# Pipelined cross-attention, sign-weight FFN, second attention and low-rank routed layer

A Trainium2 kernel in raw Bass, and a series of changes to it. Each change is traced through the code, then its result is given.

After a setup block that prepares the weights, the kernel runs one software pipeline over the batches. In trip `k` it prepares batch `k`, attends for batch `k-1` and runs the rest of the chain for batch `k-2`, with the flags `prepare`, `attend` and `chain` switching off the missing parts in the first and last trips. Each engine runs its own `body`, and ordering between engines comes from counting semaphores whose targets `nth(per, b, n)` computes as `per` counts per batch. In the attend part the scalar engine writes `prob[s % 2]` for eight steps `s`, the vector engine sums the steps into `p_sum`, and the tensor engine weighs the values in `acc` and forms the denominators in `scores[1]`. The two one-bank PSUM buffers `shared[0]` and `shared[1]`, and SBUF buffers such as `xnT`, are reused many times within one trip.

## The inputs

The reference program's inputs, by name, type and shape:

~~~text
x: float32 [32, 128, 1024]
ctx_4096: float32 [32, 128, 1024]
L0_xattn_Wq: float32 [64, 128]
L0_xattn_bq: float32 [64]
L0_xattn_Wk: float32 [64, 128]
L0_xattn_bk: float32 [64]
L0_xattn_Wv: float32 [128, 128]
L0_xattn_bv: float32 [128]
L0_ffn_weight: float32 [1024, 1024]
L0_ffn_bias: float32 [1024]
L0_ffn_gate_w: float32 [8, 1024]
L0_ffn_in_channel_scale: float32 [8, 1024]
L0_ffn_out_channel_scale: float32 [8, 1024]
L1_xattn_Wq: float32 [1024, 1024]
L1_xattn_bq: float32 [1024]
L1_xattn_Wk: float32 [1024, 1024]
L1_xattn_bk: float32 [1024]
L1_ffn_A: float32 [8, 16, 1024]
L1_ffn_B: float32 [8, 1024, 16]
L1_ffn_Wr: float32 [8, 1024]
L1_ffn_br: float32 [8]
~~~

## The kernel

This version passes the check below. Parts that the changes do not touch are left out, as marked.

~~~python
from contextlib import ExitStack
import concourse.bass as bass
from concourse import mybir
F32 = mybir.dt.float32
F32R = mybir.dt.float32r
ALU = mybir.AluOpType
ACT = mybir.ActivationFunctionType
AX_X = mybir.AxisListType.X
P = 128
HALF = 512
EPS = 1e-5
class Steps:
    def __init__(self, sem, per):
        self.sem, self.per = sem, per
    def begin(self, b):
        self.base, self.n = b * self.per, 0
    def chain(self, engine, instruction):
        self.n += 1
        instruction.then_inc(self.sem, 1)
        engine.wait_ge(self.sem, self.base + self.n)
    def end(self):
        assert self.n == self.per, (self.n, self.per)
def build(nc, x, ctx_, wq0, bq0, wk0, bk0, wv0, bv0, w_ffn, b_ffn, gate, ics, ocs,
          wq1, bq1, wk1, bk1, a1, b1, wr1, br1, out):
    NB, S, D = x.shape
    DQK = wq0.shape[0]
    E = gate.shape[0]
    R = a1.shape[1]
    HR = E * R
    T = D // P
    SCALE1 = float(D) ** -0.5
    LORA = 2.0 * E
    TS = T // 2
    assert S == P and HR == P and 2 * DQK == P and D == 2 * HALF
    top = ExitStack()
    with top:
        def sb(name, shape, dt=F32, stack=top):
            return stack.enter_context(nc.sbuf_tensor(name, shape, dt))
        def sem(name, stack=top):
            return stack.enter_context(nc.semaphore(name))
        ident = sb("ident", [P, P])
        ones = sb("ones", [P, T])
        minus_half = sb("minus_half", [P, 1])
        wqkT = sb("wqkT", [P, P])
        wvT = sb("wvT", [P, P])
        bqk_col = sb("bqk_col", [P, 1])
        bv_col = sb("bv_col", [P, 1])
        signT = sb("signT", [P, T, D], F32R)
        gateT = sb("gateT", [P, T, 32])
        fold = sb("fold", [P, E])
        ics3 = sb("ics3", [96, D], F32R)
        ocs3 = sb("ocs3", [96, D], F32R)
        bias_rows = sb("bias_rows", [P, D])
        with ExitStack() as before:
# ... lines 55 to 63 left out
        SLOTS = 8
        m_ring = sb("m_ring", [P, SLOTS, HALF], F32R)
        m_low = nc.dram_tensor("m_low", [2 * T, P, HALF], F32, kind="Internal").ap()
# ... lines 67 to 73 left out
        with ExitStack() as tmp:
# ... lines 75 to 88 left out
            def of_tile(ft, of_split, of_whole):
                return of_split[:, ft, :, :] if ft < TS else of_whole[:, ft - TS, :, :]
# ... lines 91 to 98 left out
            bank = [tmp.enter_context(nc.psum_tensor(f"setup{i}", [P, HALF], F32)) for i in range(8)]
# ... lines 100 to 123 left out
            def low_stage(ft, cols):
                return m_lo_last[:, ft, cols] if ft < TS else m_hi[:, ft - TS, cols]
# ... lines 126 to 132 left out
            with nc.Block() as block:
                @block.sync
                def _(sp):
# ... lines 136 to 144 left out
                    for n, (kind, i) in enumerate(groups):
                        if kind == "m":
                            ft, h = f_order[i // 2], i % 2
                            sp.wait_ge(copied, sum(g[0] != "sign" for g in groups[:n + 1]))
                            sp.dma_start(m_low[h * T + ft],
                                         low_stage(ft, slice(h * HALF, (h + 1) * HALF)).bitcast(F32)).then_inc(m_stored[ft], 16)
                    for ft in range(T):
                        sp.wait_ge(m_stored[ft], 2 * 16)
                @block.gpsimd
                def _(pool):
                    nc.gpsimd.memset(ident[:, :], 0.0).then_inc(ident_made, 1)
                    pool.wait_ge(ident_made, 1)
                    nc.gpsimd.affine_select(out=ident[:, :], in_=ident[:, :], compare_op=ALU.not_equal, fill=1.0,
                                            base=0, pattern=[[-1, P]], channel_multiplier=1).then_inc(ident_made, 1)
                    nc.gpsimd.memset(ones[:, :], 1.0).then_inc(ones_made, 1)
                    nc.gpsimd.memset(minus_half[:, :], -0.5)
                    nc.gpsimd.memset(gateT[:, :, :], 0.0).then_inc(fold_made, 1)
# ... lines 162 to 167 left out
                def _(act):
                    act.dma_start(a_nat[:, :, :].rearrange("p t d -> p (t d)"),
                                  a1.rearrange("h r d -> (h r) d")).then_inc(low_in, 16)
                    for h in range(E):
                        act.dma_start(b_nat[:, :, h * R:(h + 1) * R],
                                      b1[h].rearrange("(t p) r -> p t r", p=P)).then_inc(low_in, 16)
                    act.dma_start(bq1_col[:, :], bq1.rearrange("(t p) -> p t", p=P), allow_slow_non_contiguous=True).then_inc(bias_in, 16)
                    act.dma_start(bk1_col[:, :], bk1.rearrange("(t p) -> p t", p=P), allow_slow_non_contiguous=True).then_inc(bias_in, 16)
                    n_small = 0
                    for dst, src in (
# ... lines 178 to 203 left out
                def _(dve):
                    def split_keys(n):
                        nat, lo = of_tile(f_order[n], wk_nat_split, wk_nat_whole), of_tile(f_order[n], wk_lo_split, wk_lo_whole)
                        dve.wait_ge(wk_in[n], 16)
                        nc.vector.tensor_copy(wk_hi[n % 2][:, :, :], nat).then_inc(wk_hi_made, 1)
                        dve.wait_ge(wk_hi_made, n + 1)
                        nc.vector.tensor_tensor(lo, nat, wk_hi[n % 2][:, :, :].bitcast(F32), ALU.subtract).then_inc(wk_lo_made, 1)
# ... lines 211 to 218 left out
                    for n, (kind, i) in enumerate(groups):
                        if kind == "sign":
                            continue
                        if (kind, i) == ("m", 0):
                            dve.wait_ge(bias_in, 2 * 16)
                            dve.wait_ge(zeroed, 4)
                            for parts, first, full in ((bq_parts, bq_first, bq1_col), (bk_parts, bk_first, bk1_col)):
                                nc.vector.tensor_copy(parts[:, :, 0], full[:, :]).then_inc(bias_split, 1)
                                nc.vector.tensor_copy(first[:, :, 0], full[:, :]).then_inc(bias_split, 1)
                            dve.wait_ge(bias_split, 4)
                            for parts, full in ((bq_parts, bq1_col), (bk_parts, bk1_col)):
# ... lines 230 to 280 left out
                def _(pe):
                    mm = nc.tensor.matmul
                    pe.wait_ge(ident_made, 2)
                    for n, (kind, i) in enumerate(groups):
                        if n >= 8:
                            by_act = groups[n - 8][0] == "sign"
                            pe.wait_ge(signed if by_act else copied,
                                       sum((g[0] == "sign") == by_act for g in groups[:n - 7]))
                        s = bank[n % 8]
# ... lines 290 to 361 left out
        neg_max = sb("neg_max", [P, T])
        prob = [sb(f"prob{i}", [P, D]) for i in range(2)]
        p_hi = [sb(f"p_hi{i}", [P, D], F32R) for i in range(2)]
        p_lo = [sb(f"p_lo{i}", [P, D], F32R) for i in range(2)]
        p_sum = sb("p_sum", [P, D])
        x1 = sb("x1", [P, D])
        kw = x1
        kwT = sb("kwT", [P, T, P])
        den_inv = sb("den_inv", [P, T])
        den_rows = prob[0]
        unread = prob[1]
        res = sb("res", [P, D])
        xnT = sb("xnT", [P, T, P])
        oscale = sb("oscale", [P, D])
        c_val = sb("c_val", [P, D])
        stat = [sb(f"stat{i}", [P, 12]) for i in range(4)]
        mean_var = [sb(f"mean_var{i}", [P, 2]) for i in range(4)]
        neg_mean = [sb(f"neg_mean{i}", [P, 1]) for i in range(4)]
        var_eps = [sb(f"var_eps{i}", [P, 1]) for i in range(4)]
        rstd = [sb(f"rstd{i}", [P, 1]) for i in range(4)]
        shift = [sb(f"shift{i}", [P, 1]) for i in range(4)]
        logit = sb("logit", [P, E])
        r_max = [sb(f"r_max{i}", [P, 1]) for i in range(3)]
        r_bias = sb("r_bias", [P, 1])
        r_exp = [sb(f"r_exp{i}", [P, E]) for i in range(2)]
        r_sum = [sb(f"r_sum{i}", [P, 1]) for i in range(3)]
        r_inv = [sb(f"r_inv{i}", [P, 1]) for i in range(3)]
        route = sb("route", [P, E])
        route3 = sb("route3", [P, 96], F32R)
        route3T = sb("route3T", [96, P], F32R)
        key_sum = sb("key_sum", [P, 1])
        key_col = sb("key_col", [P, 1])
        xn_1 = xn_3 = p_sum
        xn_2 = oscale
        result = oscale
        attn = sb("attn", [P, P])
        gate_parts = attn
        attnT = sb("attnT", [P, P])
        low = sb("low", [P, HR])
        lowT_hi = sb("lowT_hi", [P, P], F32R)
        lowT_lo = sb("lowT_lo", [P, P], F32R)
        def psum(name, shape):
            return top.enter_context(nc.psum_tensor(name, shape, F32))
        scores = [psum(f"scores{i}", [P, D]) for i in range(2)]
        acc = psum("acc", [P, D])
        shared = [psum(f"shared{i}", [P, HALF]) for i in range(2)]
        const_made = sem("const_made")
        c_loaded = sem("c_loaded")
        xn_loaded = sem("xn_loaded")
        x1_loaded = sem("x1_loaded")
        val_loaded = sem("val_loaded")
# ... lines 413 to 415 left out
        normed = [sem(f"normed{i}") for i in range(4)]
        cT_done = sem("cT_done")
        qk_done = sem("qk_done")
        doubled = sem("doubled")
        v_done = sem("v_done")
        maxscores_done = sem("maxscores_done")
        kw_unit_done = sem("kw_unit_done")
        m_loaded = [sem(f"m_loaded{i}") for i in range(SLOTS)]
        max_turned = sem("max_turned")
        scores_done = sem("scores_done")
        pv_done = sem("pv_done")
        den_done = sem("den_done")
        den_turned = sem("den_turned")
        kwT_done = sem("kwT_done")
        xnT_done = [None] + [sem(f"xnT_done{i}") for i in (1, 2, 3)]
        gate_done = sem("gate_done")
        gate_parts_ready = sem("gate_parts_ready")
        route_done = sem("route_done")
        routeT_done = sem("routeT_done")
        iscale_done = sem("iscale_done")
        oscale_done = sem("oscale_done")
        ffn_done = sem("ffn_done")
        sc1_done = sem("sc1_done")
        attnT_done = sem("attnT_done")
        att_done = sem("att_done")
# ... lines 441 to 491 left out
        KW_UNITS = (4, 5, 7, 8, 11, 12, 13, 14, 16)
        def half(h):
            return slice(h * HALF, (h + 1) * HALF)
        def tile4(buf, h):
            return buf[:, 4 * h:4 * h + 4, :].rearrange("p t c -> p (t c)")
        def nth(per, b, n):
            if isinstance(b, int):
                return max(0, per * min(b, NB - 1) + n)
            return b * per + n
        def iterations(engine, body):
            for k in range(3):
                body(k, True, k >= 1, k >= 2)
            with engine.Fori(3, NB) as k:
                body(k, True, True, True)
            body(NB, False, True, True)
            body(NB + 1, False, False, True)
        with nc.Block() as block:
            @block.sync
            def _(sp):
                def low_unit(u):
                    sp.dma_start(m_ring[:, u % SLOTS, :].bitcast(F32), m_low[u]).then_inc(m_loaded[u % SLOTS], 16)
                def body(k, prepare, attend, chain):
                    b, a, c = k, k - 1, k - 2
                    if chain:
# ... lines 516 to 550 left out
            def _(pool):
                def norm_scale(i, b):
                    pool.wait_ge(var_ready[i], nth(1, b, 1))
                    pool.wait_ge(normed[i], nth(2, b - 1, 2) if i == 3 else nth(1, b - 1, 1))
                    pool_norm[i].begin(b)
                    pool_norm[i].chain(pool, nc.gpsimd.tensor_tensor(rstd[i][:, :], var_eps[i][:, :], minus_half[:, :], ALU.pow))
                    nc.gpsimd.tensor_tensor(shift[i][:, :], neg_mean[i][:, :], rstd[i][:, :], ALU.mult).then_inc(shift_ready[i], 1)
                    pool_norm[i].end()
                def body(k, prepare, attend, chain):
                    b, a, c = k, k - 1, k - 2
                    if chain:
# ... lines 562 to 574 left out
            def _(act):
                def normalize(i, b, to, src):
                    act.wait_ge(shift_ready[i], nth(1, b, 1))
                    nc.scalar.activation(to[:, :], src[:, :], ACT.Identity, bias=shift[i][:, :],
                                         scale=rstd[i][:, :]).then_inc(normed[i], 1)
                def normalize_half(i, b, h, to, src):
                    act.wait_ge(shift_ready[i], nth(1, b, 1))
                    nc.scalar.activation(to[:, half(h)], src[:, half(h)], ACT.Identity, bias=shift[i][:, :],
                                         scale=rstd[i][:, :]).then_inc(normed[i], 1)
                def evict_den(a, h):
                    act.wait_ge(den_turned, nth(2, a, h + 1))
                    act.wait_ge(x1_ready, nth(2, a - 1, 2))
                    nc.scalar.activation(den_rows[:, half(h)], scores[1][:, half(h)], ACT.Identity).then_inc(den_rows_ready, 1)
                def transposed_half(i, c):
                    act.wait_ge(xnT_done[i], nth(2, c, 1))
                    nc.scalar.activation(tile4(xnT, 0), shared[0][:, :], ACT.Identity).then_inc(xnT_a_ready[i], 1)
                def body(k, prepare, attend, chain):
                    b, a, c = k, k - 1, k - 2
                    if chain:
# ... lines 594 to 597 left out
                        act.wait_ge(xnT_done[1], nth(2, c, 2))
                        nc.scalar.activation(tile4(xnT, 1), shared[1][:, :], ACT.Identity).then_inc(xnT_b_ready[1], 1)
                    if chain:
                        act.wait_ge(gate_done, nth(1, c, 1))
# ... lines 602 to 612 left out
                    if chain:
                        for h in range(2):
                            act.wait_ge(y_ready, nth(2, c, h + 1))
                            act.wait_ge(ffn_done, nth(2, c - 1, 2))
                            nc.scalar.activation(tile4(y_hi, h), tile4(xnT, h), ACT.Identity).then_inc(y_hi_ready, 1)
                    if chain:
                        for h in range(2):
                            act.wait_ge(oscale_done, nth(2, c, h + 1))
                            act.wait_ge(stored, nth(16, c - 1, 16))
                            nc.scalar.activation(oscale[:, half(h)], shared[h][:, :], ACT.Identity).then_inc(oscale_ready, 1)
                    if attend:
                        act.wait_ge(kw_unit_done, nth(16, a, 16))
                        nc.scalar.activation(kw[:, half(1)], acc[:, half(1)], ACT.Identity).then_inc(kw_ready, 1)
                    for s in range(T):
                        if chain and s == 1:
                            act.wait_ge(key_col_ready, nth(1, c, 1))
                        if attend:
                            act.wait_ge(scores_done, nth(8, a, s + 1))
                            act.wait_ge(p_lo_ready, nth(8, a, s - 1))
                            act.wait_ge(p_summed, nth(7, a, (-1, 0, 1)[s] if s < 3 else s - 2))
                            nc.scalar.activation(prob[s % 2][:, :], scores[s % 2][:, :], ACT.Exp).then_inc(exp_ready, 1)
                        if chain and s == 4:
                            act.wait_ge(y_lo_ready, nth(2, c, 2))
                            transposed_half(2, c)
                        if attend:
                            act.wait_ge(exp_ready, nth(8, a, s + 1))
                            act.wait_ge(pv_done, nth(8, a, s - 1))
                            nc.scalar.activation(p_hi[s % 2][:, :], prob[s % 2][:, :], ACT.Identity).then_inc(p_hi_ready, 1)
                        if chain and s == 3:
                            act.wait_ge(x2_ready, nth(2, c, 2))
                            normalize(2, c, xn_2, res)
                        if chain and s == 6:
# ... lines 645 to 680 left out
                    if prepare:
                        act.wait_ge(v_done, nth(2, b, 1))
                        act.wait_ge(pv_done, nth(8, b - 1, 8))
                        nc.scalar.activation(tile4(v_hi, 0), scores[1][:, half(0)], ACT.Identity).then_inc(v_hi_ready, 1)
                        act.wait_ge(v_done, nth(2, b, 2))
                        nc.scalar.activation(tile4(v_hi, 1), scores[1][:, half(1)], ACT.Identity).then_inc(v_hi_ready, 1)
                    if chain:
                        act.wait_ge(l_max_ready, nth(1, c, 1))
# ... lines 689 to 695 left out
            def _(dve):
# ... lines 697 to 702 left out
                def statistics_first(i, b, src):
                    dve.wait_ge(shift_ready[i], nth(1, b - 1, 1))
                    nc.vector.bn_stats(stat[i][:, 0:6], src[:, half(0)])
                def statistics_rest(steps, i, src):
                    steps.chain(dve, nc.vector.bn_stats(stat[i][:, 6:12], src[:, half(1)]))
                    nc.vector.memset(var_eps[i][:, :], EPS)
                    steps.chain(dve, nc.vector.bn_aggr(mean_var[i][:, :], stat[i][:, :]))
                    nc.vector.tensor_scalar(neg_mean[i][:, :], mean_var[i][:, 0:1], -1.0, None, ALU.mult)
                    nc.vector.tensor_tensor(var_eps[i][:, :], mean_var[i][:, 1:2], var_eps[i][:, :], ALU.add).then_inc(var_ready[i], 1)
                def statistics(steps, i, b, src):
                    statistics_first(i, b, src)
                    statistics_rest(steps, i, src)
                def row_maximum(a, t):
                    dve.wait_ge(maxscores_done, nth(8, a, t + 1))
                    dve.wait_ge(max_turned, nth(1, a - 1, 1))
                    nc.vector.tensor_reduce(neg_max[:, t:t + 1], scores[t % 2][:, :], AX_X, ALU.max,
                                            negate=True).then_inc(row_max, 1)
                def transposed_half(i, c):
                    dve.wait_ge(xnT_done[i], nth(2, c, 2))
                    nc.vector.tensor_copy(tile4(xnT, 1), shared[1][:, :]).then_inc(xnT_b_ready[i], 1)
                def key_remainder(b, h):
                    dve.wait_ge(k_hi_ready, nth(2, b, h + 1))
                    nc.vector.scalar_tensor_tensor(k_l1[DQK:P, half(h)], scores[0][DQK:P, half(h)], bqk_col[DQK:P, :],
                                                   k_hh[DQK:P, half(h)].bitcast(F32), ALU.add,
                                                   ALU.subtract).then_inc(k_ready, 1)
                def x1_half(a, h):
                    dve.wait_ge(den_rows_ready, nth(2, a, h + 1))
                    dve_attend.chain(dve, nc.vector.tensor_tensor(den_rows[:, half(h)], acc[:, half(h)], den_rows[:, half(h)], ALU.mult))
                    nc.vector.scalar_tensor_tensor(x1[:, half(h)], den_rows[:, half(h)], bv_col[:, :], x1[:, half(h)],
                                                   ALU.add, ALU.add).then_inc(x1_ready, 1)
                def y_remainder(c, h):
                    dve.wait_ge(y_hi_ready, nth(2, c, h + 1))
                    dve.wait_ge(ffn_done, nth(2, c - 1, 2))
                    nc.vector.tensor_tensor(tile4(y_lo, h), tile4(xnT, h), tile4(y_hi, h).bitcast(F32),
                                            ALU.subtract).then_inc(y_lo_ready, 1)
                def keys_turned(a, h):
                    dve.wait_ge(sc1_done, nth(1, a - 1, 1))
                    dve.wait_ge(kwT_done, nth(2, a, 2 - h))
                    nc.vector.tensor_tensor(kwT[:, 4 * h:4 * h + 4, :], shared[h][:, :].rearrange("p (t c) -> p t c", t=4),
                                            key_bias[:, 4 * h:4 * h + 4].unsqueeze(2).to_broadcast([P, 4, P]),
                                            ALU.add).then_inc(kwT_ready, 1)
                def half_of_x2(c, h):
                    dve.wait_ge(ffn_done, nth(2, c, h + 1))
                    dve.wait_ge(oscale_ready, nth(2, c, h + 1))
                    dve_chain.chain(dve, nc.vector.tensor_tensor(oscale[:, half(h)], shared[h][:, :], oscale[:, half(h)], ALU.mult))
                    nc.vector.tensor_tensor(res[:, half(h)], res[:, half(h)], oscale[:, half(h)], ALU.add).then_inc(x2_ready, 1)
                def body(k, prepare, attend, chain):
# ... lines 750 to 758 left out
                    if chain:
                        dve.wait_ge(route_done, nth(1, c, 1))
                        nc.vector.tensor_reduce(r_max[0][:, :], shared[0][:, P:P + E], AX_X, ALU.max,
                                                negate=True).then_inc(r_max_ready, 1)
                    if attend:
                        row_maximum(a, 3)
# ... lines 765 to 776 left out
                    if chain:
                        for h in range(2):
                            dve.wait_ge(iscale_done, nth(2, c, h + 1))
                            nc.vector.tensor_tensor(tile4(xnT, h), tile4(xnT, h), shared[h][:, :], ALU.mult).then_inc(y_ready, 1)
                    if attend:
                        row_maximum(a, 6)
# ... lines 783 to 802 left out
                        nc.vector.tensor_tensor(key_col[:, :], key_sum[:, :], bqbk[:, :], ALU.add).then_inc(key_col_ready, 1)
                        dve.wait_ge(biased, nth(1, c, 1))
                    for s in range(T):
                        if attend:
                            dve.wait_ge(p_hi_ready, nth(8, a, s + 1))
                            dve.wait_ge(pv_done, nth(8, a, s - 1))
                            nc.vector.tensor_tensor(p_lo[s % 2][:, :], prob[s % 2][:, :], p_hi[s % 2][:, :].bitcast(F32),
                                                    ALU.subtract).then_inc(p_lo_ready, 1)
                            if s == 1:
                                dve.wait_ge(xnT_done[1], nth(2, c, 2))
                                dve.wait_ge(den_done, nth(1, a - 1, 1))
                                nc.vector.tensor_tensor(p_sum[:, :], prob[0][:, :], prob[1][:, :], ALU.add).then_inc(p_summed, 1)
                            if s >= 2:
                                dve.wait_ge(p_summed, nth(7, a, s - 1))
                                nc.vector.tensor_tensor(p_sum[:, :], p_sum[:, :], prob[s % 2][:, :], ALU.add).then_inc(p_summed, 1)
                        if chain and s == 0:
                            half_of_x2(c, 0)
                        if chain and s == 1:
                            half_of_x2(c, 1)
                            dve.wait_ge(x2_ready, nth(2, c, 2))
                            statistics(dve_chain, 2, c, res)
                        if chain and s == 3:
                            transposed_half(2, c)
                        if prepare and s == 3:
                            dve.wait_ge(xn_loaded, nth(16, b, 16))
                            dve_prepare.begin(b)
                            statistics(dve_prepare, 0, b, xn)
                            dve_prepare.end()
                        if chain and s == 4:
                            dve.wait_ge(sc1_done, nth(1, c, 1))
                            nc.vector.tensor_reduce(r_max[1][:, :], shared[0][:, 0:P], AX_X, ALU.max,
                                                    negate=True).then_inc(s_max_ready, 1)
                        if attend and s in (4, 6):
                            keys_turned(a, (6 - s) // 2)
                        if chain and s == 6:
                            dve.wait_ge(attn_ready, nth(1, c, 1))
                            dve_chain.chain(dve, nc.vector.reciprocal(r_inv[1][:, :], r_sum[1][:, :]))
                    if chain:
                        for h in (1, 0):
                            dve.wait_ge(att_done, nth(2, c, 2 - h))
                            nc.vector.scalar_tensor_tensor(res[:, half(h)], shared[h][:, :], r_inv[1][:, :], res[:, half(h)],
                                                           ALU.mult, ALU.add).then_inc(x3_ready, 1)
                    if chain:
                        dve.wait_ge(x3_ready, nth(2, c, 2))
                        statistics(dve_chain, 3, c, res)
                    if attend:
                        dve.wait_ge(den_done, nth(1, a, 1))
                        dve.wait_ge(den_turned, nth(2, a - 1, 2))
                        nc.vector.reciprocal(den_inv[:, :], scores[1][:, 0:T * T].rearrange("p (t e) -> p t e", t=T)[:, :, 0]
                                             ).then_inc(den_inv_ready, 1)
                    if prepare:
                        for h in range(2):
                            dve.wait_ge(q_hi_ready, nth(2, b, h + 1))
                            nc.vector.scalar_tensor_tensor(q_hl[DQK:P, half(h)], scores[0][0:DQK, half(h)], bqk_col[0:DQK, :],
                                                           q_hl[0:DQK, half(h)].bitcast(F32), ALU.add,
                                                           ALU.subtract).then_inc(q_ready, 1)
                        for h in range(2):
                            dve.wait_ge(cT_hi_ready, nth(2, b, h + 1))
                            nc.vector.tensor_tensor(tile4(cT_lo, h), shared[h][:, :], tile4(cT_hi, h).bitcast(F32),
                                                    ALU.subtract).then_inc(cT_lo_ready, 1)
                    if attend:
                        dve.wait_ge(pv_done, nth(8, a, 8))
                        dve.wait_ge(x1_loaded, nth(16, a, 16))
                        x1_half(a, 0)
                    if chain:
                        transposed_half(3, c)
                    if attend:
                        x1_half(a, 1)
                    if attend:
                        dve.wait_ge(x1_ready, nth(2, a, 2))
                        statistics_first(1, a, x1)
                    if chain:
                        dve.wait_ge(low_done, nth(1, c, 1))
                        dve_chain.chain(dve, nc.vector.tensor_tensor(logit[:, :], shared[0][:, HR:HR + E], br_rows[:, :], ALU.add))
                        nc.vector.tensor_reduce(r_max[2][:, :], logit[:, :], AX_X, ALU.max, negate=True).then_inc(l_max_ready, 1)
                    if attend:
                        statistics_rest(dve_attend, 1, x1)
                        dve_attend.end()
                    if chain:
                        dve.wait_ge(l_exp_ready, nth(1, c, 1))
                        dve.wait_ge(lowT_done, nth(1, c - 1, 1))
                        nc.vector.tensor_tensor(low[:, :].rearrange("p (h r) -> p h r", h=E),
                                                shared[0][:, 0:HR].rearrange("p (h r) -> p h r", h=E),
                                                r_exp[1][:, :].unsqueeze(2).to_broadcast([P, E, R]), ALU.mult).then_inc(low_ready, 1)
                        nc.vector.reciprocal(r_inv[2][:, :], r_sum[2][:, :]).then_inc(lora_scale_ready, 1)
                    if prepare:
                        key_remainder(b, 0)
# ... lines 890 to 911 left out
            def _(pe):
                mm = nc.tensor.matmul
                pe.wait_ge(const_made, 4)
                def transposes(h, src, semaphore):
                    for j in range(4):
                        t = 4 * h + j
                        last = nc.tensor.transpose(shared[h][:, j * P:(j + 1) * P], src[:, t * P:(t + 1) * P], ident[:, :])
                    last.then_inc(semaphore, 1)
                def values(h, a):
                    pe.wait_ge(den_rows_ready, nth(2, a, h + 1))
                    for t in range(4 * h, 4 * h + 4):
                        last = mm(scores[1][:, t * P:(t + 1) * P], xn[:, t * P:(t + 1) * P], wvT[:, :], start=True, stop=True)
                    last.then_inc(v_done, 1)
                def query_scores(a, t):
                    if t == 0:
                        pe.wait_ge(q_ready, nth(2, a, 2))
                        pe.wait_ge(k_ready, nth(2, a, 2))
                        pe.wait_ge(doubled, nth(32, a, 32))
                    elif t == 1:
                        pe.wait_ge(v_ready, nth(2, a, 2))
                    else:
                        pe.wait_ge(row_max, nth(8, a, t - 1))
                    for h in range(2):
                        last = mm(scores[t % 2][:, half(h)], q_hl[:, t * P:(t + 1) * P], k_hh[:, half(h)], start=True, stop=True)
                    last.then_inc(maxscores_done, 1)
                def keys_through_queries(a, units):
                    for u in units:
                        h, f = u // T, u % T
                        if u == 0:
                            pe.wait_ge(x1_ready, nth(2, a - 1, 2))
                            pe.wait_ge(cT_hi_ready, nth(2, a, 2))
                            pe.wait_ge(cT_lo_ready, nth(2, a, 2))
                        mm(acc[:, half(h)], cT_hi[:, f, :], m_hi[:, f, half(h)], start=f == 0, stop=False)
                        mm(acc[:, half(h)], cT_lo[:, f, :], m_hi[:, f, half(h)], start=False, stop=False)
                        pe.wait_ge(m_loaded[u % SLOTS], nth(32, a, 16 * (u // SLOTS + 1)))
                        mm(acc[:, half(h)], cT_hi[:, f, :], m_ring[:, u % SLOTS, :], start=False,
                           stop=f == T - 1).then_inc(kw_unit_done, 1)
                def out_scale(c, h):
                    pe.wait_ge(y_ready, nth(2, c, h + 1))
                    mm(shared[h][:, :], route3T[:, :], ocs3[:, half(h)], start=True, stop=True).then_inc(oscale_done, 1)
                def feed_forward(h, fs):
                    for f in fs:
                        mm(shared[h][:, :], y_hi[:, f, :], signT[:, f, half(h)], start=f == 0, stop=False)
                        last = mm(shared[h][:, :], y_lo[:, f, :], signT[:, f, half(h)], start=False, stop=f == T - 1)
                    if f == T - 1:
                        last.then_inc(ffn_done, 1)
                def key_scores(a, s):
                    if s == 0:
                        pe.wait_ge(max_ready, nth(2, a, 2))
                    elif s == 1:
                        pe.wait_ge(row_max, nth(8, a, 8))
                    else:
                        pe.wait_ge(exp_ready, nth(8, a, s - 1))
                    for h in range(2):
                        mm(scores[s % 2][:, half(h)], k_hh[:, s * P:(s + 1) * P], q_hl[:, half(h)], start=True, stop=False)
                        last = mm(scores[s % 2][:, half(h)], k_l1[:, s * P:(s + 1) * P], q_m[:, half(h)], start=False, stop=True)
                    last.then_inc(scores_done, 1)
                def weigh_values(a, s):
                    if s == 0:
                        pe.wait_ge(kw_ready, nth(2, a, 2))
                        pe.wait_ge(v_ready, nth(2, a, 2))
                    pe.wait_ge(p_hi_ready, nth(8, a, s + 1))
                    pe.wait_ge(p_lo_ready, nth(8, a, s + 1))
                    for v, p, first, end in ((v_hi, p_hi, s == 0, False), (v_lo, p_hi, False, False), (v_hi, p_lo, False, s == T - 1)):
                        for h in range(2):
                            last = mm(acc[:, half(h)], v[:, s, :], p[s % 2][:, half(h)], start=first, stop=end)
                    last.then_inc(pv_done, 1)
                def body(k, prepare, attend, chain):
                    b, a, c = k, k - 1, k - 2
                    for t in range(T):
# ... lines 982 to 997 left out
                        if chain and t == 4:
                            pe.wait_ge(route_ready, nth(1, c, 1))
                            nc.tensor.transpose(shared[1][0:96, 0:P], route3[:, :].bitcast(F32), ident[:, :]).then_inc(routeT_done, 1)
                        if chain and t == 5:
                            pe.wait_ge(routeT_ready, nth(1, c, 1))
# ... lines 1003 to 1013 left out
                        if chain and t == 2:
                            pe.wait_ge(gate_parts_ready, nth(1, c, 1))
                            mm(shared[0][:, P:P + E], gate_parts[:, :], fold[:, :], start=True, stop=True).then_inc(route_done, 1)
                        if chain and t == 6:
                            out_scale(c, 1)
                    if attend:
                        pe.wait_ge(row_max, nth(8, a, 8))
                        nc.tensor.transpose(scores[0][0:T, 0:P], neg_max[:, :], ident[:, :]).then_inc(max_turned, 1)
                    if chain:
                        pe.wait_ge(y_lo_ready, nth(2, c, 1))
# ... lines 1024 to 1035 left out
                    for s in range(T):
# ... lines 1037 to 1042 left out
                        if chain and s == 4:
                            pe.wait_ge(xnT_a_ready[2], nth(1, c, 1))
                            pe.wait_ge(xnT_b_ready[2], nth(1, c, 1))
                            pe.wait_ge(kwT_ready, nth(2, c, 2))
                            pe.wait_ge(key_col_ready, nth(1, c, 1))
                            for f in range(T):
                                mm(shared[0][:, 0:P], xnT[:, f, :], kwT[:, f, :], start=f == 0, stop=False)
                            mm(shared[0][:, 0:P], key_col[:, :].to_broadcast([P, P]), ident[:, :], start=False,
                               stop=True).then_inc(sc1_done, 1)
                        if attend and s == 4:
                            transposes(1, kw, kwT_done)
                        if chain and s == 6:
                            pe.wait_ge(attn_ready, nth(1, c, 1))
                            pe.wait_ge(kwT_ready, nth(2, a, 1))
                            nc.tensor.transpose(shared[1][:, 0:P], attn[:, :], ident[:, :]).then_inc(attnT_done, 1)
                        if attend and s == 6:
                            transposes(0, kw, kwT_done)
                        if chain and s == 7:
                            pe.wait_ge(attnT_ready, nth(1, c, 1))
                            pe.wait_ge(val_loaded, nth(16, c, 16))
                            mm(shared[1][:, :], attnT[:, :], c_val[:, half(1)], start=True, stop=True).then_inc(att_done, 1)
                            pe.wait_ge(kwT_ready, nth(2, a, 2))
                            mm(shared[0][:, :], attnT[:, :], c_val[:, half(0)], start=True, stop=True).then_inc(att_done, 1)
                        if prepare and s == 7:
                            pe.wait_ge(c_loaded, nth(16, b, 16))
                            pe.wait_ge(exp_ready, nth(8, a, 7))
                            for h in range(2):
                                mm(scores[0][:, half(h)], wqkT[:, :], c_in[:, half(h)], start=True, stop=True).then_inc(qk_done, 1)
                        if attend and s == 7:
                            pe.wait_ge(p_summed, nth(7, a, 7))
                            pe.wait_ge(exp_ready, nth(8, a, 8))
                            for t in range(T):
                                last = mm(scores[1][:, t * T:(t + 1) * T], p_sum[:, t * P:(t + 1) * P], ones[:, :], start=True, stop=True)
                            last.then_inc(den_done, 1)
                        if prepare and s == 7:
                            pe.wait_ge(x3_ready, nth(2, c, 2))
                            for h in range(2):
                                transposes(h, c_in, cT_done)
                        if attend:
                            weigh_values(a, s)
                    if attend:
                        pe.wait_ge(den_inv_ready, nth(1, a, 1))
                        for h in range(2):
                            for j in range(4):
                                t = 4 * h + j
                                last = nc.tensor.transpose(scores[1][:, t * P:(t + 1) * P],
                                                           den_inv[:, t:t + 1].to_broadcast([P, P]), ident[:, :])
                            last.then_inc(den_turned, 1)
                    if chain:
                        for h in range(2):
                            pe.wait_ge(normed[3], nth(2, c, h + 1))
                            pe.wait_ge(cT_lo_ready, nth(2, b, h + 1))
                            transposes(h, xn_3, xnT_done[3])
                    if prepare:
                        pe.wait_ge(normed[0], nth(1, b, 1))
                        values(0, a)
# ... lines 1099 to 1107 left out
                    if chain:
                        pe.wait_ge(low_ready, nth(1, c, 1))
                        nc.tensor.transpose(shared[1][:, 0:P], low[:, :], ident[:, :]).then_inc(lowT_done, 1)
                    if prepare:
                        keys_through_queries(b, range(3, KW_UNITS[0]))
                    if chain:
# ... lines 1114 to 1116 left out
                        pe.wait_ge(lowT_lo_ready, nth(1, c, 1))
                        mm(shared[0][:, :], lowT_lo[:, :], bT_hi[:, half(0)], start=False, stop=True).then_inc(out_done, 1)
                        mm(shared[1][:, :], lowT_hi[:, :], bT_hi[:, half(1)], start=True, stop=False)
                        mm(shared[1][:, :], lowT_hi[:, :], bT_lo[:, half(1)], start=False, stop=False)
                        mm(shared[1][:, :], lowT_lo[:, :], bT_hi[:, half(1)], start=False, stop=True).then_inc(out_done, 1)
                iterations(pe, body)
_INS = ['x', 'ctx_4096', 'L0_xattn_Wq', 'L0_xattn_bq', 'L0_xattn_Wk', 'L0_xattn_bk', 'L0_xattn_Wv', 'L0_xattn_bv',
        'L0_ffn_weight', 'L0_ffn_bias', 'L0_ffn_gate_w', 'L0_ffn_in_channel_scale', 'L0_ffn_out_channel_scale',
        'L1_xattn_Wq', 'L1_xattn_bq', 'L1_xattn_Wk', 'L1_xattn_bk', 'L1_ffn_A', 'L1_ffn_B', 'L1_ffn_Wr', 'L1_ffn_br']
def kernel(**inputs):
# ... lines 1127 to 1132 left out
    for name in _INS:
        a = np.ascontiguousarray(inputs[name])
        arrays[f"in_{name}"] = a
        args.append(nc.dram_tensor(f"in_{name}", a.shape, mybir.dt.from_np(a.dtype), kind="ExternalInput").ap())
    args.append(nc.dram_tensor("out_x", inputs["x"].shape, mybir.dt.float32, kind="ExternalOutput").ap())
# ... lines 1138 to 1140 left out
~~~

## The check

Each version is built for the chip and then run in the instruction-level simulator with its race detector on. The run must end, and the outputs must be finite and agree with the reference within bounds. A version can fail by a data race (a PSUM bank conflict among them), a semaphore race, a deadlock, NaN or inf, wrong values, a read of memory that it has not written, or a refusal by the build. The simulator fills memory that was never written with NaN and refuses most reads of bytes that still belong to an earlier tile.

## Change 1, to the kernel above

This one passes the check and is taken as given; some later changes start from it.

~~~diff
--- before.py
+++ after.py
@@ -397,7 +397,7 @@
         attn = sb("attn", [P, P])
         gate_parts = attn
         attnT = sb("attnT", [P, P])
-        low = sb("low", [P, HR])
+        low = attn
         lowT_hi = sb("lowT_hi", [P, P], F32R)
         lowT_lo = sb("lowT_lo", [P, P], F32R)
         def psum(name, shape):
~~~

## Change 2, on top of change 1

~~~diff
--- before.py
+++ after.py
@@ -39,7 +39,7 @@
         def sem(name, stack=top):
             return stack.enter_context(nc.semaphore(name))
         ident = sb("ident", [P, P])
-        ones = sb("ones", [P, T])
+        ones = sb("ones", [P, 32])
         minus_half = sb("minus_half", [P, 1])
         wqkT = sb("wqkT", [P, P])
         wvT = sb("wvT", [P, P])
@@ -372,6 +372,7 @@
         unread = prob[1]
         res = sb("res", [P, D])
         xnT = sb("xnT", [P, T, P])
+        den_wide = xnT[:, 0:2, :].rearrange("p t c -> p (t c)")
         oscale = sb("oscale", [P, D])
         c_val = sb("c_val", [P, D])
         stat = [sb(f"stat{i}", [P, 12]) for i in range(4)]
@@ -425,6 +426,8 @@
         scores_done = sem("scores_done")
         pv_done = sem("pv_done")
         den_done = sem("den_done")
+        den_wide_ready = sem("den_wide_ready")
+        den_cols_done = sem("den_cols_done")
         den_turned = sem("den_turned")
         kwT_done = sem("kwT_done")
         xnT_done = [None] + [sem(f"xnT_done{i}") for i in (1, 2, 3)]
@@ -629,7 +632,7 @@
                         if attend:
                             act.wait_ge(scores_done, nth(8, a, s + 1))
                             act.wait_ge(p_lo_ready, nth(8, a, s - 1))
-                            act.wait_ge(p_summed, nth(7, a, (-1, 0, 1)[s] if s < 3 else s - 2))
+                            act.wait_ge(p_summed, nth(6, a, (0, 0, 1)[s] if s < 3 else s - 2))
                             nc.scalar.activation(prob[s % 2][:, :], scores[s % 2][:, :], ACT.Exp).then_inc(exp_ready, 1)
                         if chain and s == 4:
                             act.wait_ge(y_lo_ready, nth(2, c, 2))
@@ -725,6 +728,12 @@
                     nc.vector.scalar_tensor_tensor(k_l1[DQK:P, half(h)], scores[0][DQK:P, half(h)], bqk_col[DQK:P, :],
                                                    k_hh[DQK:P, half(h)].bitcast(F32), ALU.add,
                                                    ALU.subtract).then_inc(k_ready, 1)
+                def denominators_inverse(a):
+                    dve.wait_ge(den_cols_done, nth(1, a, 1))
+                    dve.wait_ge(den_turned, nth(2, a - 1, 2))
+                    nc.vector.reciprocal(den_inv[:, :].rearrange("p (g j) -> p g j", j=2),
+                                         scores[1][:, half(1)][:, 0:2 * P].rearrange("p (j g r) -> p g j r", j=2, g=4)[:, :, :, 0]
+                                         ).then_inc(den_inv_ready, 1)
                 def x1_half(a, h):
                     dve.wait_ge(den_rows_ready, nth(2, a, h + 1))
                     dve_attend.chain(dve, nc.vector.tensor_tensor(den_rows[:, half(h)], acc[:, half(h)], den_rows[:, half(h)], ALU.mult))
@@ -812,8 +821,8 @@
                                 dve.wait_ge(xnT_done[1], nth(2, c, 2))
                                 dve.wait_ge(den_done, nth(1, a - 1, 1))
                                 nc.vector.tensor_tensor(p_sum[:, :], prob[0][:, :], prob[1][:, :], ALU.add).then_inc(p_summed, 1)
-                            if s >= 2:
-                                dve.wait_ge(p_summed, nth(7, a, s - 1))
+                            if 2 <= s < T - 1:
+                                dve.wait_ge(p_summed, nth(6, a, s - 1))
                                 nc.vector.tensor_tensor(p_sum[:, :], p_sum[:, :], prob[s % 2][:, :], ALU.add).then_inc(p_summed, 1)
                         if chain and s == 0:
                             half_of_x2(c, 0)
@@ -847,15 +856,18 @@
                         statistics(dve_chain, 3, c, res)
                     if attend:
                         dve.wait_ge(den_done, nth(1, a, 1))
-                        dve.wait_ge(den_turned, nth(2, a - 1, 2))
-                        nc.vector.reciprocal(den_inv[:, :], scores[1][:, 0:T * T].rearrange("p (t e) -> p t e", t=T)[:, :, 0]
-                                             ).then_inc(den_inv_ready, 1)
+                        nc.vector.tensor_copy(den_wide, scores[1][:, 0:2 * P]).then_inc(den_wide_ready, 1)
                     if prepare:
                         for h in range(2):
+                            if attend and h == 1:
+                                denominators_inverse(a)
                             dve.wait_ge(q_hi_ready, nth(2, b, h + 1))
                             nc.vector.scalar_tensor_tensor(q_hl[DQK:P, half(h)], scores[0][0:DQK, half(h)], bqk_col[0:DQK, :],
                                                            q_hl[0:DQK, half(h)].bitcast(F32), ALU.add,
                                                            ALU.subtract).then_inc(q_ready, 1)
+                    if attend and not prepare:
+                        denominators_inverse(a)
+                    if prepare:
                         for h in range(2):
                             dve.wait_ge(cT_hi_ready, nth(2, b, h + 1))
                             nc.vector.tensor_tensor(tile4(cT_lo, h), shared[h][:, :], tile4(cT_hi, h).bitcast(F32),
@@ -1069,15 +1081,23 @@
                             for h in range(2):
                                 mm(scores[0][:, half(h)], wqkT[:, :], c_in[:, half(h)], start=True, stop=True).then_inc(qk_done, 1)
                         if attend and s == 7:
-                            pe.wait_ge(p_summed, nth(7, a, 7))
+                            pe.wait_ge(p_summed, nth(6, a, 6))
                             pe.wait_ge(exp_ready, nth(8, a, 8))
-                            for t in range(T):
-                                last = mm(scores[1][:, t * T:(t + 1) * T], p_sum[:, t * P:(t + 1) * P], ones[:, :], start=True, stop=True)
+                            for p, first in ((p_sum, True), (prob[1], False)):
+                                for g in range(4):
+                                    last = mm(scores[1][32 * g:32 * g + 32, 0:2 * P], ones[:, :], p[:, g * 2 * P:(g + 1) * 2 * P],
+                                              start=first, stop=not first, tile_position=(0, 32 * g))
                             last.then_inc(den_done, 1)
                         if prepare and s == 7:
                             pe.wait_ge(x3_ready, nth(2, c, 2))
                             for h in range(2):
                                 transposes(h, c_in, cT_done)
+                        if attend and s == 7:
+                            pe.wait_ge(den_wide_ready, nth(1, a, 1))
+                            for j in range(2):
+                                last = nc.tensor.transpose(scores[1][:, HALF + j * P:HALF + (j + 1) * P],
+                                                           den_wide[:, j * P:(j + 1) * P], ident[:, :])
+                            last.then_inc(den_cols_done, 1)
                         if attend:
                             weigh_values(a, s)
                     if attend:
~~~

The change computes the softmax denominators with `ones` stationary, adds the last `prob[1]` on the tensor engine, and turns the result through `den_wide`, a view of `xnT`. Two things are to be checked: whether `den_wide` is written and read only while `xnT` holds nothing still needed, and whether `transposes(h, c_in, cT_done)` overwrites `shared` only after `keys_turned` has read it, in every iteration.

`den_wide` is slices 0 and 1 of `xnT`. The vector engine fills it after `dve.wait_ge(den_done, nth(1, a, 1))`, and the `sc1_done` matmuls that read `xnT` at `s == 4` stand ahead of the denominator matmuls on the tensor queue. The turn out of `den_wide` stands before `transposes(h, xn_3, xnT_done[3])`, whose count the scalar engine's `transposed_half` needs before refilling. This place holds.

`keys_turned(a, 0)` reads `shared[0]` at `s == 6`, queued behind that step's addition into `p_sum`. In trip k=1 `chain` is false, a is 0 and c is -1. The tensor engine waits `pe.wait_ge(p_summed, nth(6, a, 6))`; the sixth count is that same `s == 6` addition, ahead of the read. The `Exp` that raises `exp_ready` 8 waits, of the vector engine's counts, only for `p_summed` 5 and `p_lo_ready` 6. `pe.wait_ge(x3_ready, nth(2, c, 2))` asks for max(0, -2+2) = 0.

In the version it starts from, count seven came from `s == 7`, behind the read. Now `transposes(0, c_in, cT_done)` can write the bank during the read, a collision by the Trainium skill's page "PSUM — Partial Sum Buffer".

Verdict: it fails with a data race.

Result: the version failed with a data race.

~~~text
PsumBankConflict: PSUM bank conflict (core 0): PE WRITE(shared0) and the earlier DVE READ(shared0) both use PSUM bank 6, partitions 0-31, and nothing orders them: the earlier instruction is DVE instruction #143 and engine PE is only synchronized with DVE instructions through #142. Two engines may not access one 2048-byte PSUM bank within the same 32-partition quadrant at the same time, reads included and whether or not their bytes overlap (here partitions 0-127 on DVE and 0-127 on PE): the bank is one single-ported RAM per partition and the hardware does not arbitrate. On trn2 the NEFF runs to completion and NRT reports TRAINIUM_NC_ERROR_TYPE_PSUM_COLLISION (NRT_EXEC_COMPLETED_WITH_ERR, code 1004), a colliding read can return corrupted data and a colliding Activation or DVE write is mostly dropped; measured for every pairing of a PE write, an Activation read or write and a DVE read or write in one block, clean across quadrants and across banks. Order the two with a semaphore wait, or put them on different banks. (neuron-cc's scheduler fences such pairs, in a pass concourse does not run; Tile serializes the accesses to each PSUM bank.)
[cut]
~~~

## Change 3, on top of change 1

~~~diff
--- before.py
+++ after.py
@@ -39,7 +39,7 @@
         def sem(name, stack=top):
             return stack.enter_context(nc.semaphore(name))
         ident = sb("ident", [P, P])
-        ones = sb("ones", [P, T])
+        ones = sb("ones", [P, 32])
         minus_half = sb("minus_half", [P, 1])
         wqkT = sb("wqkT", [P, P])
         wvT = sb("wvT", [P, P])
@@ -372,6 +372,7 @@
         unread = prob[1]
         res = sb("res", [P, D])
         xnT = sb("xnT", [P, T, P])
+        den_wide = xnT[:, 0:2, :].rearrange("p t c -> p (t c)")
         oscale = sb("oscale", [P, D])
         c_val = sb("c_val", [P, D])
         stat = [sb(f"stat{i}", [P, 12]) for i in range(4)]
@@ -425,6 +426,8 @@
         scores_done = sem("scores_done")
         pv_done = sem("pv_done")
         den_done = sem("den_done")
+        den_wide_ready = sem("den_wide_ready")
+        den_cols_done = sem("den_cols_done")
         den_turned = sem("den_turned")
         kwT_done = sem("kwT_done")
         xnT_done = [None] + [sem(f"xnT_done{i}") for i in (1, 2, 3)]
@@ -629,7 +632,7 @@
                         if attend:
                             act.wait_ge(scores_done, nth(8, a, s + 1))
                             act.wait_ge(p_lo_ready, nth(8, a, s - 1))
-                            act.wait_ge(p_summed, nth(7, a, (-1, 0, 1)[s] if s < 3 else s - 2))
+                            act.wait_ge(p_summed, nth(6, a, (0, 0, 1)[s] if s < 3 else s - 2))
                             nc.scalar.activation(prob[s % 2][:, :], scores[s % 2][:, :], ACT.Exp).then_inc(exp_ready, 1)
                         if chain and s == 4:
                             act.wait_ge(y_lo_ready, nth(2, c, 2))
@@ -725,6 +728,12 @@
                     nc.vector.scalar_tensor_tensor(k_l1[DQK:P, half(h)], scores[0][DQK:P, half(h)], bqk_col[DQK:P, :],
                                                    k_hh[DQK:P, half(h)].bitcast(F32), ALU.add,
                                                    ALU.subtract).then_inc(k_ready, 1)
+                def denominators_inverse(a):
+                    dve.wait_ge(den_cols_done, nth(1, a, 1))
+                    dve.wait_ge(den_turned, nth(2, a - 1, 2))
+                    nc.vector.reciprocal(den_inv[:, :].rearrange("p (g j) -> p g j", j=2),
+                                         scores[1][:, half(1)][:, 0:2 * P].rearrange("p (j g r) -> p g j r", j=2, g=4)[:, :, :, 0]
+                                         ).then_inc(den_inv_ready, 1)
                 def x1_half(a, h):
                     dve.wait_ge(den_rows_ready, nth(2, a, h + 1))
                     dve_attend.chain(dve, nc.vector.tensor_tensor(den_rows[:, half(h)], acc[:, half(h)], den_rows[:, half(h)], ALU.mult))
@@ -847,15 +856,18 @@
                         statistics(dve_chain, 3, c, res)
                     if attend:
                         dve.wait_ge(den_done, nth(1, a, 1))
-                        dve.wait_ge(den_turned, nth(2, a - 1, 2))
-                        nc.vector.reciprocal(den_inv[:, :], scores[1][:, 0:T * T].rearrange("p (t e) -> p t e", t=T)[:, :, 0]
-                                             ).then_inc(den_inv_ready, 1)
+                        nc.vector.tensor_copy(den_wide, scores[1][:, 0:2 * P]).then_inc(den_wide_ready, 1)
                     if prepare:
                         for h in range(2):
+                            if attend and h == 1:
+                                denominators_inverse(a)
                             dve.wait_ge(q_hi_ready, nth(2, b, h + 1))
                             nc.vector.scalar_tensor_tensor(q_hl[DQK:P, half(h)], scores[0][0:DQK, half(h)], bqk_col[0:DQK, :],
                                                            q_hl[0:DQK, half(h)].bitcast(F32), ALU.add,
                                                            ALU.subtract).then_inc(q_ready, 1)
+                    if attend and not prepare:
+                        denominators_inverse(a)
+                    if prepare:
                         for h in range(2):
                             dve.wait_ge(cT_hi_ready, nth(2, b, h + 1))
                             nc.vector.tensor_tensor(tile4(cT_lo, h), shared[h][:, :], tile4(cT_hi, h).bitcast(F32),
@@ -1069,15 +1081,24 @@
                             for h in range(2):
                                 mm(scores[0][:, half(h)], wqkT[:, :], c_in[:, half(h)], start=True, stop=True).then_inc(qk_done, 1)
                         if attend and s == 7:
-                            pe.wait_ge(p_summed, nth(7, a, 7))
+                            pe.wait_ge(p_summed, nth(6, a, 6))
                             pe.wait_ge(exp_ready, nth(8, a, 8))
-                            for t in range(T):
-                                last = mm(scores[1][:, t * T:(t + 1) * T], p_sum[:, t * P:(t + 1) * P], ones[:, :], start=True, stop=True)
+                            for p, first in ((p_sum, True), (prob[1], False)):
+                                for g in range(4):
+                                    last = mm(scores[1][32 * g:32 * g + 32, 0:2 * P], ones[:, :], p[:, g * 2 * P:(g + 1) * 2 * P],
+                                              start=first, stop=not first, tile_position=(0, 32 * g))
                             last.then_inc(den_done, 1)
                         if prepare and s == 7:
                             pe.wait_ge(x3_ready, nth(2, c, 2))
+                            pe.wait_ge(kwT_ready, nth(2, a, 2))
                             for h in range(2):
                                 transposes(h, c_in, cT_done)
+                        if attend and s == 7:
+                            pe.wait_ge(den_wide_ready, nth(1, a, 1))
+                            for j in range(2):
+                                last = nc.tensor.transpose(scores[1][:, HALF + j * P:HALF + (j + 1) * P],
+                                                           den_wide[:, j * P:(j + 1) * P], ident[:, :])
+                            last.then_inc(den_cols_done, 1)
                         if attend:
                             weigh_values(a, s)
                     if attend:
~~~

The change computes the denominators from `p_sum` and `prob[1]` through `den_wide`, waits on `p_summed` by sixes, and adds a `kwT_ready` wait before the `c_in` transposes. Two things are to be checked: whether the vector engine's increments of `p_summed` per batch match the counts every wait assumes, and whether the denominator matmuls read a settled `p_sum` that counts the last `prob[1]` once.

The vector engine raises `p_summed` once at `s == 1` and, under `if s >= 2:`, once at each of steps 2 to 7. That is seven per batch, and its own wait `nth(7, a, s - 1)` agrees. The scalar engine's `Exp` wait and `pe.wait_ge(p_summed, nth(6, a, 6))` count six. In the first attend trip, a=0, the tensor engine is therefore released with one addition still to come.

The denominator matmuls then read `p_sum`. At `s == 7` the vector engine waits for `p_hi_ready` 8, `pv_done` 6 and `p_summed` 6, and rewrites `p_sum`. `pv_done` 6 belongs to `weigh_values(a, 5)`, which is ahead of the denominator matmuls; `dve.wait_ge(den_done, nth(1, a, 1))` comes only after the loop. So the write is unordered against the read. Should the addition land first, step 7's `prob[1]` is counted twice, in `p_sum` and in the matmuls over `prob[1]`.

The drift is a second fault: at a=1, `s == 2` the `Exp` wait asks for 7, already reached. That is a later trip, so the `p_sum` race comes first.

Verdict: it fails with a data race.

Result: the version failed with a data race.

~~~text
RaceCondition: Single-core race (core 0)
WRITE(p_sum) without proper synchronization with prior op READ(p_sum) which is PE instruction #820, but this WRITE is only synchronized with PE instructions through #811.
Prior Instruction I-3389 :  PE Matmult wait:S[exp_ready]>=8 out=[dt.float32@scores1_set:[[1024, 32], [1, 256]]] in=[dt.float32@p_sum_set:[[1024, 128], [1, 256]], dt.float32@ones_set:[[32, 128], [1, 32]]] start_tensor_calc=True stop_tensor_calc=False tile_size=(128, 32) tile_position=(0, 0) 
Current Instruction I-2296 : DVE TensorTensor wait:S[p_summed]>=6 out=[dt.float32@p_sum_set:[[1024, 128], [1, 1024]]] in=[dt.float32@p_sum_set:[[1024, 128], [1, 1024]], dt.float32@prob1_set:[[1024, 128], [1, 1024]]] op=AluOpType.add  update:S[p_summed]++1
~~~

## Change 4, on top of change 1

~~~diff
--- before.py
+++ after.py
@@ -39,7 +39,7 @@
         def sem(name, stack=top):
             return stack.enter_context(nc.semaphore(name))
         ident = sb("ident", [P, P])
-        ones = sb("ones", [P, T])
+        ones = sb("ones", [P, 32])
         minus_half = sb("minus_half", [P, 1])
         wqkT = sb("wqkT", [P, P])
         wvT = sb("wvT", [P, P])
@@ -372,6 +372,7 @@
         unread = prob[1]
         res = sb("res", [P, D])
         xnT = sb("xnT", [P, T, P])
+        den_wide = xnT[:, 0:2, :].rearrange("p t c -> p (t c)")
         oscale = sb("oscale", [P, D])
         c_val = sb("c_val", [P, D])
         stat = [sb(f"stat{i}", [P, 12]) for i in range(4)]
@@ -425,6 +426,8 @@
         scores_done = sem("scores_done")
         pv_done = sem("pv_done")
         den_done = sem("den_done")
+        den_wide_ready = sem("den_wide_ready")
+        den_cols_done = sem("den_cols_done")
         den_turned = sem("den_turned")
         kwT_done = sem("kwT_done")
         xnT_done = [None] + [sem(f"xnT_done{i}") for i in (1, 2, 3)]
@@ -629,7 +632,7 @@
                         if attend:
                             act.wait_ge(scores_done, nth(8, a, s + 1))
                             act.wait_ge(p_lo_ready, nth(8, a, s - 1))
-                            act.wait_ge(p_summed, nth(7, a, (-1, 0, 1)[s] if s < 3 else s - 2))
+                            act.wait_ge(p_summed, nth(6, a, (0, 0, 1)[s] if s < 3 else s - 2))
                             nc.scalar.activation(prob[s % 2][:, :], scores[s % 2][:, :], ACT.Exp).then_inc(exp_ready, 1)
                         if chain and s == 4:
                             act.wait_ge(y_lo_ready, nth(2, c, 2))
@@ -725,6 +728,12 @@
                     nc.vector.scalar_tensor_tensor(k_l1[DQK:P, half(h)], scores[0][DQK:P, half(h)], bqk_col[DQK:P, :],
                                                    k_hh[DQK:P, half(h)].bitcast(F32), ALU.add,
                                                    ALU.subtract).then_inc(k_ready, 1)
+                def denominators_inverse(a):
+                    dve.wait_ge(den_cols_done, nth(1, a, 1))
+                    dve.wait_ge(den_turned, nth(2, a - 1, 2))
+                    nc.vector.reciprocal(den_inv[:, :].rearrange("p (g j) -> p g j", j=2),
+                                         scores[1][:, half(1)][:, 0:2 * P].rearrange("p (j g r) -> p g j r", j=2, g=4)[:, :, :, 0]
+                                         ).then_inc(den_inv_ready, 1)
                 def x1_half(a, h):
                     dve.wait_ge(den_rows_ready, nth(2, a, h + 1))
                     dve_attend.chain(dve, nc.vector.tensor_tensor(den_rows[:, half(h)], acc[:, half(h)], den_rows[:, half(h)], ALU.mult))
@@ -812,8 +821,8 @@
                                 dve.wait_ge(xnT_done[1], nth(2, c, 2))
                                 dve.wait_ge(den_done, nth(1, a - 1, 1))
                                 nc.vector.tensor_tensor(p_sum[:, :], prob[0][:, :], prob[1][:, :], ALU.add).then_inc(p_summed, 1)
-                            if s >= 2:
-                                dve.wait_ge(p_summed, nth(7, a, s - 1))
+                            if 2 <= s < T - 1:
+                                dve.wait_ge(p_summed, nth(6, a, s - 1))
                                 nc.vector.tensor_tensor(p_sum[:, :], p_sum[:, :], prob[s % 2][:, :], ALU.add).then_inc(p_summed, 1)
                         if chain and s == 0:
                             half_of_x2(c, 0)
@@ -847,15 +856,18 @@
                         statistics(dve_chain, 3, c, res)
                     if attend:
                         dve.wait_ge(den_done, nth(1, a, 1))
-                        dve.wait_ge(den_turned, nth(2, a - 1, 2))
-                        nc.vector.reciprocal(den_inv[:, :], scores[1][:, 0:T * T].rearrange("p (t e) -> p t e", t=T)[:, :, 0]
-                                             ).then_inc(den_inv_ready, 1)
+                        nc.vector.tensor_copy(den_wide, scores[1][:, 0:2 * P]).then_inc(den_wide_ready, 1)
                     if prepare:
                         for h in range(2):
+                            if attend and h == 1:
+                                denominators_inverse(a)
                             dve.wait_ge(q_hi_ready, nth(2, b, h + 1))
                             nc.vector.scalar_tensor_tensor(q_hl[DQK:P, half(h)], scores[0][0:DQK, half(h)], bqk_col[0:DQK, :],
                                                            q_hl[0:DQK, half(h)].bitcast(F32), ALU.add,
                                                            ALU.subtract).then_inc(q_ready, 1)
+                    if attend and not prepare:
+                        denominators_inverse(a)
+                    if prepare:
                         for h in range(2):
                             dve.wait_ge(cT_hi_ready, nth(2, b, h + 1))
                             nc.vector.tensor_tensor(tile4(cT_lo, h), shared[h][:, :], tile4(cT_hi, h).bitcast(F32),
@@ -1069,15 +1081,24 @@
                             for h in range(2):
                                 mm(scores[0][:, half(h)], wqkT[:, :], c_in[:, half(h)], start=True, stop=True).then_inc(qk_done, 1)
                         if attend and s == 7:
-                            pe.wait_ge(p_summed, nth(7, a, 7))
+                            pe.wait_ge(p_summed, nth(6, a, 6))
                             pe.wait_ge(exp_ready, nth(8, a, 8))
-                            for t in range(T):
-                                last = mm(scores[1][:, t * T:(t + 1) * T], p_sum[:, t * P:(t + 1) * P], ones[:, :], start=True, stop=True)
+                            for p, first in ((p_sum, True), (prob[1], False)):
+                                for g in range(4):
+                                    last = mm(scores[1][32 * g:32 * g + 32, 0:2 * P], ones[:, :], p[:, g * 2 * P:(g + 1) * 2 * P],
+                                              start=first, stop=not first, tile_position=(0, 32 * g))
                             last.then_inc(den_done, 1)
                         if prepare and s == 7:
                             pe.wait_ge(x3_ready, nth(2, c, 2))
+                            pe.wait_ge(kwT_ready, nth(2, a, 2))
                             for h in range(2):
                                 transposes(h, c_in, cT_done)
+                        if attend and s == 7:
+                            pe.wait_ge(den_wide_ready, nth(1, a, 1))
+                            for j in range(2):
+                                last = nc.tensor.transpose(scores[1][:, HALF + j * P:HALF + (j + 1) * P],
+                                                           den_wide[:, j * P:(j + 1) * P], ident[:, :])
+                            last.then_inc(den_cols_done, 1)
                         if attend:
                             weigh_values(a, s)
                     if attend:
~~~

The change makes six additions into `p_sum`, adds the last `prob[1]` by matmul, turns the denominators through `den_wide`, and adds a `kwT_ready` wait before the `c_in` transposes. Two things are to be checked: whether `keys_turned` has finished reading `shared` before those transposes write it, in iterations without `chain` too, and whether `den_wide` occupies `xnT` only between its other uses.

`keys_turned` runs at `s` 4 and 6 with `h` 1 and 0, and each call raises `kwT_ready` once. `pe.wait_ge(kwT_ready, nth(2, a, 2))` stands ahead of `transposes(h, c_in, cT_done)`. In trip k=1, without `chain`, a=0 makes it 2, so both reads of `shared` are finished, although `x3_ready` with c=-1 asks for 0. In trip 0 it asks for 0 and `attend` is false. The `kwT_done` counts that `keys_turned` needs are issued at `s == 4` and `s == 6`, ahead of the wait, so no circle forms.

`den_wide` is filled after `den_done`, whose matmuls follow the `sc1_done` reads of `xnT` on the tensor queue; the Trainium skill's page "TensorE: Matmul & The Clock Gate" has matmuls complete in program order. After that fill the vector engine rewrites `xnT` only past `den_cols_done` in `denominators_inverse`. The scalar engine's `transposed_half(3, c)` needs `xnT_done[3]`, raised behind the turns. In trip 1 the scalar engine passes `v_done`, raised by `values(0, a)` behind them too, before any refill.

Verdict: it passes the check.

Result: the version passed the check.

## Change 5, to the kernel above

~~~diff
--- before.py
+++ after.py
@@ -629,7 +629,7 @@
                         if attend:
                             act.wait_ge(scores_done, nth(8, a, s + 1))
                             act.wait_ge(p_lo_ready, nth(8, a, s - 1))
-                            act.wait_ge(p_summed, nth(7, a, (-1, 0, 1)[s] if s < 3 else s - 2))
+                            act.wait_ge(p_summed, nth(6, a, (0, 0, 1)[s] if s < 3 else s - 2))
                             nc.scalar.activation(prob[s % 2][:, :], scores[s % 2][:, :], ACT.Exp).then_inc(exp_ready, 1)
                         if chain and s == 4:
                             act.wait_ge(y_lo_ready, nth(2, c, 2))
~~~

The change makes the scalar engine's wait before each `ACT.Exp` count `p_summed` in sixes per batch and replaces the first step's offset of -1 with 0. Two things are to be checked: whether that count matches the vector engine's increments of `p_summed` in every batch, and whether each `Exp` overwrites `prob[s % 2]` only after the addition into `p_sum` has read its earlier contents.

The vector engine raises `p_summed` once at `s == 1` and once at each of steps 2 to 7, seven per batch; its own wait is `nth(7, a, s - 1)`, and the tensor engine's is `nth(7, a, 7)`. The scalar engine's wait now multiplies the batch by 6. At a=0 the product is zero and the targets equal the old ones. From step 1 of a=1 on they lag.

`Exp` at `s == 2` overwrites `prob[0]`, which the `s == 1` addition `prob[0][:, :], prob[1][:, :]` into `p_sum` reads. At a=1 that addition raises count 8. The wait asks for `nth(6, 1, 1)`, which is 7, a value batch 0 alone has reached. The other two waits before this `Exp` are `scores_done` 11, a tensor-engine count, and `p_lo_ready` 9, raised by the `s == 0` subtraction, which the vector engine issues before the addition.

So once step 0's `p_lo` is written, the scalar engine can put step 2's exponentials into `prob[0]` while the addition has yet to read step 0's. The write and the read are unordered.

Verdict: it fails with a data race.

Result: the version failed with a data race.

~~~text
RaceCondition: Single-core race (core 0)
WRITE(prob0) without proper synchronization with prior op READ(prob0) which is DVE instruction #192, but this WRITE is only synchronized with DVE instructions through #188.
Prior Instruction I-2404 : DVE TensorTensor wait:S[den_done]>=1 out=[dt.float32@p_sum_set:[[1024, 128], [1, 1024]]] in=[dt.float32@prob0_set:[[1024, 128], [1, 1024]], dt.float32@prob1_set:[[1024, 128], [1, 1024]]] op=AluOpType.add  update:S[p_summed]++1
Current Instruction I-1695 : ACT Activation wait:S[p_summed]>=7 out=[dt.float32@prob0_set:[[1024, 128], [1, 1024]]] in=[dt.float32@scores0_set:[[1024, 128], [1, 1024]], 0, 1, 0] func=ActivationFunctionType.Exp  update:S[exp_ready]++1
~~~
